# A change to a kernel

A Trainium2 kernel in raw Bass. Each change is traced through the code before it is run; then its result is given, and at the end why.

## The inputs

From the reference program:

~~~python
kernel_name = 'mk_sandwich_d1_jaxref_r8_b5ac5e'
~~~

The reference program's inputs, by name, type and shape:

~~~text
L0_attn_x: float32 [8, 256, 128]
L0_attn_Wq: float32 [128, 128]
L0_attn_bq: float32 [128]
L0_attn_Wk: float32 [128, 128]
L0_attn_bk: float32 [128]
L0_attn_Wv: float32 [128, 128]
L0_attn_bv: float32 [128]
L0_attn_q_conv: float32 [128, 4]
L0_attn_k_conv: float32 [128, 4]
L0_attn_v_conv: float32 [128, 4]
L0_attn_Wa: float32 [128, 16]
L0_attn_ba: float32 [16]
L0_attn_Wb: float32 [128, 16]
L0_attn_bb: float32 [16]
L0_attn_Wg: float32 [128, 128]
L0_attn_bg: float32 [128]
L0_attn_gn_scale: float32 [128]
L0_attn_gn_bias: float32 [128]
L0_attn_Wo: float32 [128, 128]
L0_attn_bo: float32 [128]
L0_ffn_norm_weight: float32 [128]
L0_ffn_router_weight: float32 [8, 128]
L0_ffn_gate_up_weight: float32 [8, 704, 128]
L0_ffn_down_weight: float32 [8, 128, 352]
L0_ffn_residual_alpha: float32 []
~~~

## The kernel

This version passes the check below. Parts that the changes do not touch are left out, as marked.

~~~python
import concourse.bass as bass
from concourse import mybir
from contextlib import ExitStack
F32 = mybir.dt.float32
I32 = mybir.dt.int32
BF16 = mybir.dt.bfloat16
ALU = mybir.AluOpType
ACT = mybir.ActivationFunctionType
AX = mybir.AxisListType
P = 128
B, S = 8, 256
H, D = 16, 8
NE, HID = 8, 352
C = 8
NH = 2
SH = S // NH
CH = SH // C
NC = S // C
T = B * S // P
G = 4
TG = T // G
N = TG * P
KW = 4
PAD = S + KW - 1
LN_EPS, GN_EPS, RMS_EPS, QK_EPS = 1e-5, 1e-5, 1e-6, 1e-6
HC = [(0, 128), (128, 128), (256, 96)]
NLOW = C * (C - 1) // 2
LOW = [sum(C - 1 - k for k in range(i)) for i in range(C)]
DB = 32
NB = S // DB
CB = DB // C
SLOTS = D + C
RING = 4
DL = D // 2
ROUND = 1.5 * 2 ** 23
NT = (B * S * 2 + NE * (P - 1)) // P
RG = 8
SLOTS_DVE = [1, 3, 5, 7, 8, 9, 10, 11, 12]
class Steps:
    def __init__(self, eng, sem):
        self.eng, self.sem, self.n = eng, sem, 0
    def step(self, ins):
        ins.then_inc(self.sem, 1)
        self.n = self.n + 1
    def link(self, ins):
        self.step(ins)
        self.eng.wait_ge(self.sem, self.n)
    def wait(self):
        self.eng.wait_ge(self.sem, self.n)
def group(g):
    return g // 2, TG * (g % 2)
def out_product(eng, slots, s, n, qn, states, us, aq_low, aq_diag, signal):
    dst = slots[:, s].rearrange("p (c r) d -> p r c d", r=C)
    c0, c1 = n * CB, (n + 1) * CB
# ... lines 55 to 72 left out
def build(nc, x, Wq, bq, Wk, bk, Wv, bv, q_conv, k_conv, v_conv, Wa, ba, Wb, bb, Wg, bg,
          gn_scale, gn_bias, Wo, bo, norm_w, router_t, gu_t, down_t, res_alpha, conv_rows, head_mask, batch_mask, out):
    ctx = ExitStack()
    with ctx:
        def sb(name, shape):
            return ctx.enter_context(nc.sbuf_tensor(name, shape, F32))
        def sem(name):
            return ctx.enter_context(nc.semaphore(name))
        qkv_d = nc.dram_tensor("qkv_scratch", [NH, 3, B, P, SH], F32, kind="Internal").ap()
        ab_d = nc.dram_tensor("ab_scratch", [NH, 2, B, H, SH], F32, kind="Internal").ap()
        o_d = nc.dram_tensor("o_scratch", [NB, B, P, DB], F32, kind="Internal").ap()
        nm_d = nc.dram_tensor("expert_inputs", [B * S, P], F32, kind="Internal").ap()
        y_d = nc.dram_tensor("expert_rows", [2 * B * S + NT * P, P], F32, kind="Internal").ap()
        w_proj = sb("w_proj", [P, 4, P])
# ... lines 87 to 92 left out
        bias_qkvg = sb("bias_qkvg", [P, 4])
# ... lines 94 to 98 left out
        zeros = sb("zeros", [P, P])
        ident = sb("ident", [P, P])
        h_mask = sb("h_mask", [P, P])
        b_mask = sb("b_mask", [P, B])
        mhalf = sb("mhalf", [P, TG])
        ranks = sb("ranks", [P, NE])
        x_all = sb("x_all", [P, T, P])
        x_bh = x_all[:, :, :].rearrange("p (b h) f -> p b h f", h=NH)
        xn = sb("xn", [P, 2, TG, P])
        x_pad = sb("x_pad", [P, B, PAD])
        gateT = sb("gateT", [P, B, S])
        qs = sb("qs", [P, 2, 3, TG, P])
        ab_sb = sb("ab_sb", [2 * H, B, SH])
        raw = sb("raw", [P, NH, 3, D, SH])
        ab_bh = sb("ab_bh", [P, NH, 2, SH])
        kn = sb("kn", [P, S, D])
        qn = sb("qn", [P, S, D])
        wx = sb("wx", [P, S, D])
        us = sb("us", [P, S, D])
        ring = sb("ring", [P, 2 * RING * C * D * (D + 1)])
# ... lines 119 to 121 left out
        slots_buf = sb("slots_buf", [P, 8192])
        slots = slots_buf[:, 0:SLOTS * DB * D].rearrange("p (s t d) -> p s t d", s=SLOTS, t=DB)
        ss = sb("ss", [P, 2, SH])
        rn = sb("rn", [P, 2, SH])
        gram = sb("gram", [P, NLOW, CH])
        aq_low = sb("aq_low", [P, NLOW, NC])
        aq_diag = sb("aq_diag", [P, C, NC])
        dec = sb("dec", [P, NLOW, NC])
        gc = sb("gc", [P, C, NC])
        gc_neg = sb("gc_neg", [P, C, CH])
        tail = sb("tail", [P, C - 1, CH])
        stats = sb("stats", [P, T, 6])
# ... lines 134 to 146 stand in the diff
        past_no = sb("past_no", [P, NT])
# ... lines 148 to 154 stand in the diff
        weight = sb("weight", [P, T, 2])
        slot_f = sb("slot_f", [P, T, 2])
        tile_ei = ctx.enter_context(nc.sbuf_tensor("tile_ei", [P, NT + 1], I32))
        tile_of = sb("tile_of", [P, T, 2])
        row_of = sb("row_of", [P, T, 2])
        dest_f = sb("dest_f", [P, NT])
        src_f = sb("src_f", [P, NT])
        dest = ctx.enter_context(nc.sbuf_tensor("dest", [P, NT], I32))
# ... lines 163 to 177 stand in the diff
        gu_w = raw[:, :, :, :, :].rearrange("p a w d t -> p (a w d t)")[:, 0:NE * 2 * HID].rearrange("p (e n) -> p e n", e=NE)
        down_w = ring[:, 0:NE * 3 * P].rearrange("p (e j n) -> p e j n", e=NE, j=3)
        gT = slots_buf[:, SLOTS * DB * D:SLOTS * DB * D + B * S].rearrange("p (n b t) -> p n b t", n=NB, b=B)
        yT = wx[:, :, :].rearrange("p t d -> p (t d)").rearrange("p (b t) -> p b t", b=B)
        h_all = kn[:, :, :].rearrange("p t d -> p (t d)").rearrange("p (i f) -> p i f", i=T)
        nm = qs[:, :, :, :, :].rearrange("p a w j t -> p (a w j t)")[:, 0:T * P].rearrange("p (i f) -> p i f", i=T)
# ... lines 184 to 186 left out
        FT = 2 * T
# ... lines 188 to 201 left out
        banks = ctx.enter_context(nc.psum_tensor("banks", [P, 8, N], F32))
# ... lines 203 to 207 left out
        ab_out = [sem(f"ab_out{h}") for h in range(NH)]
        raw_in = [sem(f"raw_in{h}") for h in range(NH)]
        v_in = [sem(f"v_in{h}") for h in range(NH)]
        ab_in = [sem(f"ab_in{h}") for h in range(NH)]
        og_out = [sem(f"og_out{n}") for n in range(NB)]
        gT_in = sem("gT_in")
        out_done = sem("out_done")
        vec, pool_s, act_s = sem("vec_steps"), sem("pool_steps"), sem("act_steps")
        const_ready, tap_ready, biases_ready = sem("const_ready"), sem("tap_ready"), sem("biases_ready")
# ... lines 217 to 225 stand in the diff
        ring_ready, carry_ready, scan = sem("ring_ready"), sem("carry_ready"), sem("scan_steps")
        slots_pool, slots_dve, slots_used = sem("slots_pool"), sem("slots_dve"), sem("slots_used")
        og_sum, og_sq = sem("og_sum"), sem("og_sq")
        gn_var, gn_rstd, gn_ready, gn_psum, gn_coef = (sem("gn_var"), sem("gn_rstd"), sem("gn_ready"), sem("gn_psum"),
# ... lines 230 to 236 stand in the diff
        one_tile_ready, numbers_ready = sem("one_tile_ready"), sem("numbers_ready")
        row_hot_ready, rows_psum = sem("row_hot_ready"), sem("rows_psum")
        src_ready, dest_ready, number_ready = sem("src_ready"), sem("dest_ready"), sem("number_ready")
# ... lines 240 to 251 left out
        def _(sp):
            for g in range(G):
                h, b0 = group(g)
# ... lines 255 to 273 left out
            for g in range(G):
                h, b0 = group(g)
                for w in range(3):
                    sp.wait_ge(silu_ready, 3 * g + w + 1)
                    sp.dma_start(qkv_d[h, w, b0:b0 + TG].rearrange("b p t -> p b t"),
                                 qs[:, g % 2, w, :, :]).then_inc(qs_out[g], 16)
                if g % 2:
                    sp.wait_ge(qs_out[g - 1], 3 * 16)
                    sp.wait_ge(qs_out[g], 3 * 16)
                    for w in (0, 1):
                        sp.dma_start(raw[:, h, w, :, :], qkv_d[h, w].rearrange("b (h d) t -> (b h) d t", h=H)
                                     ).then_inc(raw_in[h], 16)
                    sp.dma_start(raw[:, h, 2, :, :], qkv_d[h, 2].rearrange("b (h d) t -> (b h) d t", h=H)
# ... lines 287 to 297 stand in the diff
                sp.wait_ge(xn_ready, (G + g + 1) * TG)
                sp.dma_start(nm_d.rearrange("(i p) f -> p i f", p=P)[:, g * TG:(g + 1) * TG],
                             nm[:, g * TG:(g + 1) * TG, :]).then_inc(nm_out, 16)
            for k in range(2):
                sp.wait_ge(y_out[k], 16 * ((NT + 1 - k) // 2))
# ... lines 303 to 305 left out
            for g in range(G):
                sp.wait_ge(result_ready, g + 1)
                sp.dma_start(out.rearrange("(i p) f -> p i f", p=P)[:, g * TG:(g + 1) * TG, :],
                             x_all[:, g * TG:(g + 1) * TG, :]).then_inc(out_done, 16)
            sp.wait_ge(out_done, G * 16)
        @block.scalar
        def _(act):
# ... lines 313 to 315 left out
            for i, v in enumerate((bq, bk, bv, bg)):
                act.dma_start(bias_qkvg[:, i:i + 1], col(v)).then_inc(w_bias, 16)
            act.dma_start(bias_ab[0:H, :], col(ba)).then_inc(w_bias, 16)
# ... lines 319 to 330 stand in the diff
                               banks[:, 6, 0:NLOW * CH].rearrange("p (m c) -> p m c", m=NLOW)).then_inc(aq_moved, 1)
                nc.scalar.copy(aq_diag[:, :, h * CH:(h + 1) * CH],
                               banks[:, 7, 0:C * CH].rearrange("p (m c) -> p m c", m=C)).then_inc(aq_moved, 1)
            def pad(g):
                h, b0 = group(g)
                act.wait_ge(xT_psum, g + 1)
                nc.scalar.copy(x_pad[:, b0:b0 + TG, KW - 1 + h * SH:KW - 1 + (h + 1) * SH],
                               banks[:, 0, :].rearrange("p (b t) -> p b t", b=TG)).then_inc(xnT_ready, 1)
# ... lines 339 to 342 left out
            for g in range(G):
                h, b0 = group(g)
                if 0 < g < G - 1:
                    pad(g + 1)
# ... lines 347 to 362 stand in the diff
                                     ACT.Identity, bias=bias_ab[:, 0:1]).then_inc(ab_moved, 1)
                if g % 2:
                    act.wait_ge(ab_moved, g + 1)
                    nc.scalar.activation(ab_sb[:, :, :], ab_sb[:, :, :], ACT.Sigmoid).then_inc(ab_sig, 1)
                    act.wait_ge(ab_sig, h + 1)
# ... lines 368 to 375 stand in the diff
            act.wait_ge(decay_ready, NH)
            act.wait_ge(u_ready, NH)
            with act.Fori(0, NC // (2 * RING)) as it:
                for k in range(2 * RING):
                    if k % RING == 0:
                        act.wait_ge(scan, it * (8 * 2 * RING) + (8 * max(k - RING, 0) + 2 if k else 1))
                        nc.scalar.copy(ws[:, k:k + RING, :, :, D].rearrange("p c r d -> p (c r) d"),
                                       us[:, bass.ds(it * (2 * RING * C) + k * C, RING * C), :]).then_inc(ring_ready, 1)
# ... lines 384 to 397 left out
            for b in range(B):
                nc.scalar.activation(yT[:, b, :].rearrange("p (n t) -> p n t", n=NB), gT[:, :, b, :], ACT.Identity,
                                     scale=gn_ab[:, 0, b:b + 1], bias=gn_ab[:, 1, b:b + 1]).then_inc(y_aff, 1)
            for g in range(G):
# ... lines 402 to 404 left out
                for j in range(TG):
                    i = g * TG + j
                    nc.scalar.activation(xn[:, g % 2, j, :], banks[:, 4 + g, j * P:(j + 1) * P], ACT.Identity,
                                         scale=rstd[:, i:i + 1], bias=shift[:, i:i + 1]).then_inc(ln_ready, 1)
            act.wait_ge(w_in, N_W * 16)
            for g in range(G):
# ... lines 411 to 418 stand in the diff
                    act.wait_ge(gu_psum, j - 1)
                nc.scalar.activation(xgT[:, k, :], banks[:, 7 * k, 0:P], ACT.Copy,
                                     scale=normw_sb[:, 0:1]).then_inc(xgT_ready, 1)
            def gate(j, k, first=False):
# ... lines 423 to 425 left out
                nc.scalar.activation(hidden[:, k, :], banks[:, 1 + k, 0:3 * P], ACT.Silu).then_inc(gate_done, 1)
# ... lines 427 to 459 left out
        def _(pool):
            own = Steps(pool, pool_s)
            gp = nc.gpsimd
            own.step(gp.memset(mhalf[:, :], -0.5))
            own.link(gp.memset(ident[:, :], 0.0))
            gp.affine_select(out=ident[:, :], in_=ident[:, :], compare_op=ALU.not_equal, fill=1.0, base=0,
                             pattern=[[-1, P]], channel_multiplier=1).then_inc(const_ready, 1)
            gp.memset(x_pad[:, :, 0:KW - 1], 0.0).then_inc(const_ready, 1)
            def root(n):
                pool.wait_ge(var_ready, n + 1)
                k = (n % G) * TG
                gp.tensor_tensor(rstd[:, k:k + TG], mv[:, k:k + TG, 1], mhalf[:, :], ALU.pow).then_inc(rstd_ready, 1)
            root(0)
            root(1)
            gp.memset(states[:, 0, 0:D * DL], 0.0).then_inc(scan, 1)
            gp.memset(states[:, 0, D * DL:D * D], 0.0).then_inc(scan, 1)
# ... lines 476 to 481 stand in the diff
                    allow_small_or_imprecise_dtypes=True).then_inc(const_ready, 1)
            gp.iota(column_no[:, :, :], pattern=[[2 * P, T], [0, 2]], base=2 * P, channel_multiplier=0,
                    allow_small_or_imprecise_dtypes=True).then_inc(tables_ready, 1)
            gp.iota(in_column[:, :, :], pattern=[[0, T], [1, 2]], base=0, channel_multiplier=2,
# ... lines 486 to 490 left out
            own.wait()
            gp.affine_select(out=l_tri[:, :], in_=l_tri[:, :], compare_op=ALU.is_gt, fill=0.0, base=0,
                             pattern=[[1, P]], channel_multiplier=-1).then_inc(const_ready, 1)
            k4 = kn[:, :, :].rearrange("p (c r) e -> p r c e", r=C)
            q4 = qn[:, :, :].rearrange("p (c r) e -> p r c e", r=C)
            for h in range(NH):
                c0, c1 = h * CH, (h + 1) * CH
                pool.wait_ge(ab_out[h], 32)
# ... lines 499 to 504 stand in the diff
                own.wait()
                for i in range(C - 3, -1, -1):
                    n = C - 2 - i
                    own.link(gp.tensor_tensor(dec[:, LOW[i] + 1:LOW[i] + 1 + n, c0:c1],
                                              dec[:, LOW[i + 1]:LOW[i + 1] + n, c0:c1],
                                              al[:, i + 1:i + 2, :].broadcast_to([P, n, CH]), ALU.mult))
                gp.tensor_tensor(gc[:, 1:C, c0:c1], dec[:, 0:C - 1, c0:c1],
                                 al[:, 0:1, :].broadcast_to([P, C - 1, CH]), ALU.mult).then_inc(decay_ready, 1)
                pool.wait_ge(kq_ready, 2 * (h + 1))
                if h:
                    pool.wait_ge(qk_psum, h)
                for i in range(C - 1):
                    n = C - 1 - i
                    gp.tensor_tensor(qk[:, LOW[i]:LOW[i] + n], q4[:, i + 1:C, c0:c1],
                                     k4[:, i:i + 1, c0:c1].broadcast_to([P, n, CH, D]), ALU.mult).then_inc(qk_ready, 1)
                gp.tensor_tensor(qk[:, NLOW:NLOW + C], q4[:, :, c0:c1], k4[:, :, c0:c1], ALU.mult).then_inc(qk_ready, 1)
                for i in range(C - 1):
# ... lines 522 to 528 stand in the diff
                                 gc[:, :, c0:c1].unsqueeze(3).broadcast_to([P, C, CH, D]), ALU.mult).then_inc(qg_ready, 1)
                pool.wait_ge(kd_ready, h + 1)
            for h in range(NH):
                c0, c1 = h * CH, (h + 1) * CH
                pool.wait_ge(aq_moved, 2 * (h + 1))
                gp.tensor_tensor(aq_low[:, :, c0:c1], aq_low[:, :, c0:c1], dec[:, :, c0:c1], ALU.mult).then_inc(aq_ready, 1)
            pool.wait_ge(qk_psum, NH)
            for i in range(1, C):
                own.step(gp.memset(slots[:, D + i].rearrange("p (c r) d -> p c r d", r=C)[:, :, 0:i], 0.0))
            own.wait()
            pool.wait_ge(qg_ready, NH)
            pool.wait_ge(aq_ready, NH)
            for n in range(NB):
                pool.wait_ge(scan, 8 * CB * (n + 1) + 2)
                for s in range(SLOTS):
# ... lines 544 to 547 left out
                    out_product(gp, slots, s, n, qn, states, us, aq_low, aq_diag, slots_pool)
            pool.wait_ge(gn_var, 1)
            gp.tensor_tensor(gn_s[:, 4:5], gn_s[:, 3:4], mhalf[:, 0:1], ALU.pow).then_inc(gn_rstd, 1)
# ... lines 551 to 561 stand in the diff
                             column_no[:, :, :].rearrange("p i k -> p (i k)").unsqueeze(2).broadcast_to([P, FT, NT]),
                             ALU.mult).then_inc(numbers_ready, 1)
            pool.wait_ge(nm_out, G * 16)
# ... lines 565 to 579 left out
            for g in range(G):
                root(3 * G + g)
        @block.vector
        def _(dve):
# ... lines 584 to 596 stand in the diff
                roots[0] += 1
                dve.wait_ge(rstd_ready, roots[0])
            def scale_shift(g):
                await_root()
                k = slice(g * TG, (g + 1) * TG)
                v.scalar_tensor_tensor(shift[:, k], mv[:, k, 0], -1.0, rstd[:, k], ALU.mult, ALU.mult).then_inc(shift_ready, 1)
# ... lines 603 to 605 left out
            for j in range(TG):
                v.tensor_scalar(xn[:, 0, j, :], x_bh[:, j, 0, :], mv[:, j, 0:1], rstd[:, j:j + 1],
                                ALU.subtract, ALU.mult).then_inc(xn_ready, 1)
# ... lines 609 to 618 left out
            def ln_in(g):
                h, b0 = group(g)
# ... lines 621 to 625 left out
                    dve.wait_ge(xT_psum, g - 1)
                for j in range(TG):
                    v.tensor_scalar(xn[:, g % 2, j, :], x_bh[:, b0 + j, h, :], mv[:, k + j, 0:1], rstd[:, k + j:k + j + 1],
# ... lines 629 to 635 stand in the diff
                                        ALU.subtract).then_inc(edge_ready, 1)
            ln_in(1)
            edges(0)
# ... lines 639 to 641 left out
            k4 = kn[:, :, :].rearrange("p (c r) e -> p r c e", r=C)
            w4 = wx[:, :, :].rearrange("p (c r) e -> p r c e", r=C)
            u4 = us[:, :, :].rearrange("p (c r) e -> p r c e", r=C)
# ... lines 645 to 680 stand in the diff
                    tw = w_tmp[:, 0:n * CH * D].rearrange("p (r c e) -> p r c e", r=n, c=CH)
                    tu = u_tmp[:, 0:n * CH * D].rearrange("p (r c e) -> p r c e", r=n, c=CH)
                    own.step(v.tensor_tensor(tw, m, w4[:, i:i + 1, c0:c1].broadcast_to([P, n, CH, D]), ALU.mult))
                    own.step(v.tensor_tensor(tu, m, u4[:, i:i + 1, c0:c1].broadcast_to([P, n, CH, D]), ALU.mult))
# ... lines 685 to 687 left out
                    ins = v.tensor_tensor(u4[:, i + 1:C, c0:c1], u4[:, i + 1:C, c0:c1], tu, ALU.subtract)
                    if i < C - 2:
                        own.link(ins)
                    else:
                        ins.then_inc(u_ready, 1)
# ... lines 693 to 752 left out
            for b in range(B):
                dve.wait_ge(y_aff, b + 1)
                v.tensor_tensor(yT[:, b, :], yT[:, b, :], gateT[:, b, :], ALU.mult).then_inc(y_ready, 1)
# ... lines 756 to 762 left out
            scale_shift(G - 1)
            for g in range(G):
                tl = slice(g * TG, (g + 1) * TG)
# ... lines 766 to 810 stand in the diff
            own.link(v.tensor_tensor_scan(flat(incl), all_ones[:, :], total, 0.0, ALU.mult, ALU.add))
            own.link(v.tensor_tensor(flat(place), flat(incl), total, ALU.subtract))
            start, count, tiles, first, shift_e, last = (r_e[:, k, :] for k in range(6))
            own.step(v.tensor_copy(start, place[:, :, 0, 0]))
            own.step(v.tensor_tensor(count, incl[:, :, T - 1, 1], place[:, :, 0, 0], ALU.subtract))
            own.wait()
# ... lines 817 to 832 left out
            v.scalar_tensor_tensor(row_of[:, :, :], tile_of[:, :, :], -float(P), slot_f[:, :, :],
                                   ALU.mult, ALU.add).then_inc(at_ready, 2)
# ... lines 835 to 837 left out
            v.tensor_tensor(tile_one, tile_no[:, 0:NT].unsqueeze(1).broadcast_to(wide),
                            flat_ik(tile_of).unsqueeze(2).broadcast_to(wide), ALU.is_equal).then_inc(one_tile_ready, 1)
            for q in range(4):
                c0, c1 = q * FT // 4, (q + 1) * FT // 4
                v.tensor_tensor(row_hot[:, c0:c1, :], col_no[:, :].unsqueeze(1).broadcast_to([P, c1 - c0, P]),
                                flat_ik(row_of)[:, c0:c1].unsqueeze(2).broadcast_to([P, c1 - c0, P]),
                                ALU.is_equal).then_inc(row_hot_ready, 1)
                if q == 0:
# ... lines 846 to 857 stand in the diff
            own.link(v.tensor_scalar(tile_e[:, :], tile_e[:, :], NE - 1.0, None, ALU.min))
            own.link(v.tensor_copy(tile_ei[:, :], tile_e[:, :]))
            def expert(j):
                return dve.value_load(tile_ei[0:1, bass.ds(j, 1)], min_val=0, max_val=NE - 1)
            dve.wait_ge(rows_psum, 1)
            v.tensor_copy(dest_f[:, :], banks[:, 7, 0:NT]).then_inc(number_ready, 1)
            dve.wait_ge(number_ready, 1)
            v.tensor_tensor(dest_f[:, :], dest_f[:, :], banks[:, 7, NT:2 * NT], ALU.add).then_inc(number_ready, 1)
# ... lines 866 to 902 left out
            e_last = expert(NT - 1)
            hide(NT - 2, 1)
# ... lines 905 to 912 stand in the diff
                        i = g * TG + j
                        own.step(v.scalar_tensor_tensor(h_all[:, i, :], y_in[g][:, j, k, :], weight[:, i, k:k + 1],
                                                        h_all[:, i, :], ALU.mult, ALU.add))
                    own.wait()
# ... lines 917 to 921 left out
            for g in range(G):
                tl = slice(g * TG, (g + 1) * TG)
# ... lines 924 to 926 left out
        def _(pe):
            mm = nc.tensor.matmul
            pe.wait_ge(const_ready, 2)
            def transpose(g):
# ... lines 931 to 933 left out
                for j in range(TG):
                    ins = nc.tensor.transpose(banks[:, 0, j * P:(j + 1) * P], xn[:, g % 2, j, :], ident[:, :])
                ins.then_inc(xT_psum, 1)
            def sum_qk(h):
# ... lines 938 to 940 left out
                for m0, m1, bank in ((0, NLOW, 6), (NLOW, NLOW + C, 7)):
                    for e in range(D):
                        ins = mm(banks[:, bank, 0:(m1 - m0) * CH], ident[:, :], qk[:, m0:m1, :, e],
# ... lines 944 to 946 left out
            for g in range(G):
                h, b0 = group(g)
                pe.wait_ge(xnT_ready, g + 1)
                for w in range(3):
# ... lines 951 to 953 left out
                    if g:
                        pe.wait_ge(silu_ready, 3 * (g - 1) + w + 1)
                    for k in range(KW):
                        ins = mm(banks[:, 1 + w, :], w_tap[:, w, k, :],
                                 x_pad[:, b0:b0 + TG, k + h * SH:k + (h + 1) * SH], start=(k == 0), stop=(k == KW - 1))
                    ins.then_inc(proj_psum, 1)
                rhs = x_pad[:, b0:b0 + TG, KW - 1 + h * SH:KW - 1 + (h + 1) * SH]
# ... lines 961 to 977 stand in the diff
                    if n == NB - 1 and s in SLOTS_DVE:
                        by_dve += products(s)
# ... lines 980 to 986 left out
            pe.wait_ge(gate_ready, G)
# ... lines 988 to 993 left out
            for g in range(G):
                for j in range(TG):
                    i = g * TG + j
                    pe.wait_ge(y_ready, i // NH + 1)
                    dst = banks[:, 4 + g, j * P:(j + 1) * P]
                    ins = mm(dst, yT[:, i // NH, (i % NH) * P:(i % NH + 1) * P], w_o[:, :], start=True, stop=True)
                ins.then_inc(wo_psum, 1)
            for g in range(G):
                pe.wait_ge(xn_ready, (G + g + 1) * TG)
                for j in range(TG):
                    ins = nc.tensor.transpose(banks[:, g, j * P:(j + 1) * P], nm[:, g * TG + j, :], ident[:, :])
                ins.then_inc(xT_psum, 1)
            pe.wait_ge(xnT_ready, 2 * G)
            for i in range(T):
# ... lines 1008 to 1020 stand in the diff
                if c % (FT // 4) == 0:
                    pe.wait_ge(row_hot_ready, c // (FT // 4) + 1)
                ins = mm(banks[:, 7, 0:2 * NT], row_hot[:, c, :], tile_hot[:, c].rearrange("p w t -> p (w t)"),
                         start=(c == 0), stop=(c == FT - 1))
            ins.then_inc(rows_psum, 1)
            def turn(j, k, slot, loads, first=False):
# ... lines 1027 to 1029 left out
                nc.tensor.transpose(banks[:, 7 * k, 0:P], xg[:, slot, :], ident[:, :]).then_inc(xgT_psum, 1)
            def gate_up(j, k, first=False):
# ... lines 1032 to 1036 left out
                for bank, at in ((1 + k, 0), (3 + k, HID)):
                    for q, (h0, m) in enumerate(HC):
                        ins = mm(banks[0:m, bank, q * P:(q + 1) * P], gu_cur[:, k, at + h0:at + h0 + m], rhs,
                                 start=True, stop=True)
                ins.then_inc(gu_psum, 1)
            def down(j, k, first=False):
# ... lines 1043 to 1046 left out
                for q, (_, m) in enumerate(HC):
                    ins = mm(banks[:, 5 + k, 0:P], hidden[0:m, k, q * P:(q + 1) * P], down_cur[0:m, k, q, :],
# ... lines 1049 to 1106 left out
~~~

## The check

Each version is built for the chip and then run in the instruction-level simulator with its race detector on. The run must end, and the outputs must be finite and agree with the reference within bounds. A version can fail by a data race, a semaphore race, a deadlock, NaN or inf, wrong values, a read of memory that it has not written, or a refusal by the build. The simulator fills memory that was never written with NaN and refuses most reads of bytes that still belong to an earlier tile. The race detector takes semaphore waits and drains, with what follows from them, as order. Queue order serves between TensorE's matmuls and transposes, except in the row-tile case below; on another engine it does not order a compute instruction's write after an earlier compute instruction's read, whatever the distance. It also counts as data races, when nothing orders them, two engines on one PSUM bank and 32-partition quadrant, reads included; two matmuls from different row tiles of one tiling mode into one bank and quadrant; and two Pool instructions in which different Q7 cores both read or both write the same 16 partitions, the cores being counted from each operand's start partition. A wait on an engine's compute instruction covers its earlier compute instructions. Most reads of SBUF or PSUM bytes last written under another tensor's name are refused, padding included.

## Change 1, to the kernel above

~~~diff
--- before.py
+++ after.py
@@ -134,13 +134,15 @@
         mv = sb("mv", [P, T, 2])
         rstd = sb("rstd", [P, T])
         shift = sb("shift", [P, T])
-        rms = sb("rms", [P, T])
+        spread = sb("spread", [P, 2, T])
+        factor = sb("factor", [P, 2, T])
         gn_part = sb("gn_part", [P, 2, NB])
         gn_s = sb("gn_s", [P, 8])
         gn_rhs = sb("gn_rhs", [P, 2, B])
         gn_ab = sb("gn_ab", [P, 2, B])
-        l_tri = sb("l_tri", [P, P])
+        l_tri = ctx.enter_context(nc.sbuf_tensor("l_tri", [P, P], BF16))
         all_ones = sb("all_ones", [P, 2 * P])
+        ones_16 = ctx.enter_context(nc.sbuf_tensor("ones_16", [P, P], BF16))
         col_no = sb("col_no", [P, P])
         column_no = sb("column_no", [P, T, 2])
         in_column = sb("in_column", [P, T, 2])
@@ -148,7 +150,7 @@
         tile_e = sb("tile_e", [P, NT + 1])
         tile_no = col_no[:, 0:NT + 1]
         tile_cmp = sb("tile_cmp", [P, NT + 1, NE])
-        onehot = sb("onehot", [P, NE, T, 2])
+        onehot = ctx.enter_context(nc.sbuf_tensor("onehot", [P, NE, T, 2], BF16))
         incl = sb("incl", [P, NE, T, 2])
         place = sb("place", [P, NE, T, 2])
         r_e = sb("r_e", [P, 6, NE])
@@ -163,15 +165,16 @@
         src = ctx.enter_context(nc.sbuf_tensor("src", [P, NT], I32))
         r_a = sb("r_a", [P, T, NE])
         r_b = sb("r_b", [P, T, NE])
-        r_one = sb("r_one", [P, T, NE])
-        r_two = sb("r_two", [P, T, NE])
+        r_c = sb("r_c", [P, T, NE])
+        r_p = sb("r_p", [P, T, NE])
         r_s = sb("r_s", [P, 6, T])
         conv_r = slots_buf[:, 0:3 * KW * P].rearrange("p (w k f) -> p w k f", w=3, k=KW)
-        square = ring[:, 0:2 * D * SH]
+        QK = (NLOW + C) * CH * D
+        square = slots_buf[:, QK:QK + 2 * D * SH]
         kk = ring[:, 0:NLOW * CH * D].rearrange("p (m c e) -> p m c e", m=NLOW, c=CH)
         TMP = (C - 1) * CH * D
         w_tmp, u_tmp = ring[:, 0:TMP], ring[:, TMP:2 * TMP]
-        qk = slots_buf[:, 0:(NLOW + C) * CH * D].rearrange("p (m c e) -> p m c e", m=NLOW + C, c=CH)
+        qk = slots_buf[:, 0:QK].rearrange("p (m c e) -> p m c e", m=NLOW + C, c=CH)
         og = qs[:, :, :, :, :].rearrange("p a w j t -> p (a w j t)")[:, 0:S * D].rearrange(
             "p (n d t) -> p n d t", n=NB, d=D)
         sq_dump = xn[:, :, :, :].rearrange("p a j t -> p a (j t)")
@@ -217,9 +220,11 @@
         var_ready, rstd_ready = sem("var_ready"), sem("rstd_ready")
         xn_ready, xT_psum, xnT_ready = sem("xn_ready"), sem("xT_psum"), sem("xnT_ready")
         proj_psum, edge_ready, silu_ready = sem("proj_psum"), sem("edge_ready"), sem("silu_ready")
+        gate_psum, gram_psum, kk_ready = sem("gate_psum"), sem("gram_psum"), sem("kk_ready")
+        v_scaled, gram_used = sem("v_scaled"), sem("gram_used")
         gate_ready, ab_moved, ab_sig = sem("gate_ready"), sem("ab_moved"), sem("ab_sig")
         sq_ready, ss_ready, root_ready = sem("sq_ready"), sem("ss_ready"), sem("root_ready")
-        kq_ready, gram_ready = sem("kq_ready"), sem("gram_ready")
+        kq_ready = sem("kq_ready")
         decay_ready, kd_ready, qg_ready = sem("decay_ready"), sem("kd_ready"), sem("qg_ready")
         qk_ready, qk_psum, aq_moved = sem("qk_ready"), sem("qk_psum"), sem("aq_moved")
         u_ready, aq_ready, ln_used = sem("u_ready"), sem("aq_ready"), sem("ln_used")
@@ -230,7 +235,7 @@
                                                        sem("gn_coef"))
         y_aff, y_ready, wo_psum = sem("y_aff"), sem("y_ready"), sem("wo_psum")
         shift_ready, ln_ready = sem("shift_ready"), sem("ln_ready")
-        rms_in, rms_ready = sem("rms_in"), sem("rms_ready")
+        h_ready = sem("h_ready")
         logit_psum, exp_in, exp_done = sem("logit_psum"), sem("exp_in"), sem("exp_done")
         onehot_ready, rank_psum, tables_ready = sem("onehot_ready"), sem("rank_psum"), sem("tables_ready")
         nm_out, at_ready, tile_hot_ready = sem("nm_out"), sem("at_ready"), sem("tile_hot_ready")
@@ -287,11 +292,16 @@
                                  ).then_inc(v_in[h], 16)
             sp.wait_ge(u_ready, NH)
             sp.dma_start(gu_w, gu_t).then_inc(gu_in, 16)
+            def back(n):
+                sp.wait_ge(og_out[n], 16)
+                sp.dma_start(gT[:, n], o_d[n].rearrange("b p t -> p b t")).then_inc(gT_in, 16)
             for n in range(NB):
                 sp.wait_ge(og_sum, n + 1)
                 sp.dma_start(o_d[n].rearrange("b (h d) t -> (b h) d t", h=H), og[:, n]).then_inc(og_out[n], 16)
-                sp.wait_ge(og_out[n], 16)
-                sp.dma_start(gT[:, n], o_d[n].rearrange("b p t -> p b t")).then_inc(gT_in, 16)
+                if n >= 2:
+                    back(n - 2)
+            back(NB - 2)
+            back(NB - 1)
             for q, (h0, m) in enumerate(HC):
                 sp.dma_start(down_w[0:m, :, q, :], down_t[:, h0:h0 + m, :].rearrange("e p n -> p e n")).then_inc(down_in, 16)
             for g in range(G):
@@ -319,12 +329,13 @@
             act.dma_start(bias_ab[H:2 * H, :], col(bb)).then_inc(w_bias, 16)
             def squares(h):
                 act.wait_ge(raw_in[h], 2 * 16)
-                if h:
-                    act.wait_ge(u_ready, h)
                 nc.scalar.activation(square, raw[:, h, 0:2].rearrange("p w d t -> p (w d t)"),
                                      ACT.Square).then_inc(sq_ready, 1)
                 act.wait_ge(ss_ready, h + 1)
-                nc.scalar.activation(rn[:, :, :], ss[:, :, :], ACT.Sqrt).then_inc(root_ready, 1)
+                if h:
+                    act.wait_ge(kq_ready, 2 * h)
+                nc.scalar.activation(rn[:, :, :].rearrange("p w t -> p (w t)"), banks[:, 3, 0:2 * SH] if h else
+                                     ss[:, :, :].rearrange("p w t -> p (w t)"), ACT.Sqrt).then_inc(root_ready, 1)
             def move_aq(h):
                 act.wait_ge(qk_psum, h + 1)
                 nc.scalar.copy(aq_low[:, :, h * CH:(h + 1) * CH],
@@ -347,16 +358,14 @@
                 if g >= 2:
                     act.wait_ge(qs_out[g - 2], 3 * 16)
                 for w in range(3):
-                    act.wait_ge(proj_psum, 5 * g + w + 1)
+                    act.wait_ge(proj_psum, 4 * g + w + 1)
                     if h == 0:
                         act.wait_ge(edge_ready, (3 * g + w + 1) * (KW - 1))
                     nc.scalar.activation(qs[:, g % 2, w].rearrange("p j t -> p (j t)"), banks[:, 1 + w, :], ACT.Silu,
                                          bias=conv_b[:, w, KW - 1:KW]).then_inc(silu_ready, 1)
-                act.wait_ge(proj_psum, 5 * g + 4)
-                nc.scalar.activation(gateT[:, b0:b0 + TG, h * SH:(h + 1) * SH],
-                                     banks[:, 4, :].rearrange("p (b t) -> p b t", b=TG), ACT.Silu,
-                                     bias=bias_qkvg[:, 3:4]).then_inc(gate_ready, 1)
-                act.wait_ge(proj_psum, 5 * g + 5)
+                    if g == 2 and w == 1:
+                        squares(0)
+                act.wait_ge(proj_psum, 4 * g + 4)
                 if g == 2:
                     act.wait_ge(ab_out[0], 32)
                 nc.scalar.activation(ab_sb[:, b0:b0 + TG, :], banks[0:2 * H, 5, :].rearrange("p (b t) -> p b t", b=TG),
@@ -368,8 +377,12 @@
                     for k in range(2):
                         act.dma_start(ab_d[h, k].rearrange("b h t -> h b t"),
                                       ab_sb[k * H:(k + 1) * H, :, :]).then_inc(ab_out[h], 16)
-                if g == 2:
-                    squares(0)
+            for g in range(G):
+                h, b0 = group(g)
+                act.wait_ge(gate_psum, g + 1)
+                nc.scalar.activation(gateT[:, b0:b0 + TG, h * SH:(h + 1) * SH],
+                                     banks[:, 4 + g % 2, :].rearrange("p (b t) -> p b t", b=TG), ACT.Silu,
+                                     bias=bias_qkvg[:, 3:4]).then_inc(gate_ready, 1)
             squares(1)
             for h in range(NH):
                 move_aq(h)
@@ -411,8 +424,9 @@
                 act.wait_ge(xT_psum, G + g + 1)
                 nc.scalar.activation(xnT[:, g * N:(g + 1) * N], banks[:, g, :], ACT.Copy,
                                      scale=normw_sb[:, 0:1]).then_inc(xnT_ready, 1)
-            act.wait_ge(exp_in, 1)
-            nc.scalar.activation(r_b[:, :, :], r_a[:, :, :], ACT.Exp).then_inc(exp_done, 1)
+            act.wait_ge(exp_in, 2)
+            nc.scalar.activation(r_p[:, :, :], r_c[:, :, :], ACT.Exp).then_inc(exp_done, 1)
+            nc.scalar.activation(r_s[:, 3, :], r_s[:, 2, :], ACT.Exp).then_inc(exp_done, 1)
             def rows(j, k, first=False):
                 act.wait_ge(xgT_psum, j + 1)
                 if not first:
@@ -476,6 +490,7 @@
             gp.iota(ranks[:, :], pattern=[[-1, NE]], base=NE, channel_multiplier=0,
                     allow_small_or_imprecise_dtypes=True).then_inc(const_ready, 1)
             gp.memset(all_ones[:, :], 1.0).then_inc(const_ready, 1)
+            gp.memset(ones_16[:, :], 1.0).then_inc(const_ready, 1)
             own.step(gp.memset(zeros[:, :], 0.0))
             own.step(gp.memset(l_tri[:, :], 1.0))
             gp.iota(col_no[:, :], pattern=[[1, P]], base=0, channel_multiplier=0,
@@ -499,6 +514,9 @@
                 pool.dma_start(ab_bh[:, h, :, :], ab_d[h].rearrange("k b h t -> (b h) k t")).then_inc(ab_in[h], 16)
                 pool.wait_ge(ab_in[h], 16)
                 al = ab_bh[:, h, 0, :].rearrange("p (c r) -> p r c", r=C)
+                pool.wait_ge(v_in[h], 16)
+                gp.tensor_tensor(us[:, h * SH:(h + 1) * SH, :].rearrange("p t d -> p d t"), raw[:, h, 2],
+                                 ab_bh[:, h, 1:2, :].broadcast_to([P, D, SH]), ALU.mult).then_inc(v_scaled, 1)
                 for i in range(C - 1):
                     own.step(gp.tensor_copy(dec[:, LOW[i], c0:c1], al[:, i + 1, :]))
                 own.step(gp.tensor_copy(gc[:, 0, c0:c1], al[:, 0, :]))
@@ -522,7 +540,7 @@
                     own.step(gp.tensor_copy(tail[:, i, :], dec[:, LOW[i] + C - 2 - i, c0:c1]))
                 own.wait()
                 pool.wait_ge(qk_ready, C * (h + 1))
-                pool.wait_ge(gram_ready, h + 1)
+                pool.wait_ge(kk_ready, (C - 1) * (h + 1))
                 gp.tensor_tensor(k4[:, 0:C - 1, c0:c1], k4[:, 0:C - 1, c0:c1],
                                  tail[:, :, :].unsqueeze(3).broadcast_to([P, C - 1, CH, D]), ALU.mult).then_inc(kd_ready, 1)
                 gp.tensor_tensor(q4[:, :, c0:c1], q4[:, :, c0:c1],
@@ -551,11 +569,14 @@
             for g in range(G):
                 root(G + g)
             for g in range(G):
-                root(2 * G + g)
-            for g in range(G):
-                pool.wait_ge(rms_in, g + 1)
+                pool.wait_ge(var_ready, 2 * G + g + 1)
                 k = g * TG
-                gp.tensor_tensor(rms[:, k:k + TG], rms[:, k:k + TG], mhalf[:, :], ALU.pow).then_inc(rms_ready, 1)
+                gp.tensor_tensor(factor[:, :, k:k + TG], spread[:, :, k:k + TG],
+                                 mhalf[:, :].unsqueeze(1).broadcast_to([P, 2, TG]), ALU.pow).then_inc(rstd_ready, 1)
+            pool.wait_ge(rstd_ready, 3 * G)
+            for i in range(T):
+                gp.tensor_scalar(h_all[:, i, :], x_all[:, i, :], mv[:, i, 0:1], factor[:, 0, i:i + 1],
+                                 ALU.subtract, ALU.mult).then_inc(h_ready, 1)
             pool.wait_ge(tables_ready, 3)
             pool.wait_ge(one_tile_ready, 1)
             gp.tensor_tensor(tile_hot[:, :, 0, :], tile_one,
@@ -584,13 +605,15 @@
             own = Steps(dve, vec)
             v = nc.vector
             roots = [0]
-            def statistics(g, src):
+            def moments(g, src):
                 for j in range(TG):
                     own.step(v.bn_stats(stats[:, g * TG + j, :], src(j)))
                 own.wait()
                 for j in range(TG):
                     own.step(v.bn_aggr(mv[:, g * TG + j, :], stats[:, g * TG + j, :]))
                 own.wait()
+            def statistics(g, src):
+                moments(g, src)
                 k = slice(g * TG, (g + 1) * TG)
                 v.tensor_scalar(mv[:, k, 1], mv[:, k, 1], LN_EPS, None, ALU.add).then_inc(var_ready, 1)
             def await_root():
@@ -629,7 +652,7 @@
                                     ALU.subtract, ALU.mult).then_inc(xn_ready, 1)
             def edges(g):
                 for w in range(3):
-                    dve.wait_ge(proj_psum, 5 * g + w + 1)
+                    dve.wait_ge(proj_psum, 4 * g + w + 1)
                     for t in range(KW - 1):
                         col = banks[:, 1 + w, :].rearrange("p (b t) -> p b t", b=TG)[:, :, t]
                         v.tensor_scalar(col, col, conv_b[:, w, KW - 2 - t:KW - 1 - t], None,
@@ -645,36 +668,38 @@
             for h in range(NH):
                 c0, c1 = h * CH, (h + 1) * CH
                 t0, t1 = h * SH, (h + 1) * SH
-                dve.wait_ge(sq_ready, h + 1)
-                v.tensor_reduce(ss[:, :, :], square.rearrange("p (w d t) -> p w t d", w=2, d=D),
-                                AX.X, ALU.add).then_inc(ss_ready, 1)
-                dve.wait_ge(ab_in[h], 16)
-                dve.wait_ge(v_in[h], 16)
-                be_t = ab_bh[:, h, 1:2, :]
-                own.step(v.tensor_tensor(us[:, t0:t1, :].rearrange("p t d -> p d t"), raw[:, h, 2],
-                                         be_t.broadcast_to([P, D, SH]), ALU.mult))
+                if h == 0:
+                    dve.wait_ge(sq_ready, 1)
+                    v.tensor_reduce(ss[:, :, :], square.rearrange("p (w d t) -> p w t d", w=2, d=D),
+                                    AX.X, ALU.add).then_inc(ss_ready, 1)
                 dve.wait_ge(root_ready, h + 1)
                 own.link(v.tensor_scalar(rn[:, :, :], rn[:, :, :], QK_EPS, None, ALU.add))
                 own.link(v.reciprocal(rn[:, :, :], rn[:, :, :]))
-                for w, dst in ((1, kn), (0, qn)):
+                def normed(w, dst):
                     v.tensor_tensor(dst[:, t0:t1, :].rearrange("p t d -> p d t"), raw[:, h, w],
                                     rn[:, w:w + 1, :].broadcast_to([P, D, SH]), ALU.mult).then_inc(kq_ready, 1)
-                dve.wait_ge(kq_ready, 2 * (h + 1))
+                normed(1, kn)
+                dve.wait_ge(kq_ready, 2 * h + 1)
+                dve.wait_ge(ab_in[h], 16)
                 be = ab_bh[:, h, 1, :]
                 own.link(v.tensor_tensor(wx[:, t0:t1, :], kn[:, t0:t1, :], be.unsqueeze(2).broadcast_to([P, SH, D]), ALU.mult))
                 for i in range(C - 1):
                     n = C - 1 - i
-                    own.step(v.tensor_tensor(kk[:, LOW[i]:LOW[i] + n], w4[:, i + 1:C, c0:c1],
-                                             k4[:, i:i + 1, c0:c1].broadcast_to([P, n, CH, D]), ALU.mult))
-                own.wait()
-                v.tensor_reduce(gram[:, :, :], kk, AX.X, ALU.add).then_inc(gram_ready, 1)
-                dve.wait_ge(gram_ready, h + 1)
+                    v.tensor_tensor(kk[:, LOW[i]:LOW[i] + n], w4[:, i + 1:C, c0:c1],
+                                    k4[:, i:i + 1, c0:c1].broadcast_to([P, n, CH, D]), ALU.mult).then_inc(kk_ready, 1)
+                normed(0, qn)
                 dve.wait_ge(decay_ready, h + 1)
                 own.step(v.tensor_scalar(gc_neg[:, :, :], gc[:, :, c0:c1], -1.0, None, ALU.mult))
-                own.step(v.tensor_tensor(gram[:, :, :], gram[:, :, :], dec[:, :, c0:c1], ALU.mult))
                 own.wait()
-                own.link(v.tensor_tensor(w4[:, :, c0:c1], w4[:, :, c0:c1],
+                dve.wait_ge(kk_ready, (C - 1) * (h + 1))
+                own.step(v.tensor_tensor(w4[:, :, c0:c1], w4[:, :, c0:c1],
                                          gc_neg[:, :, :].unsqueeze(3).broadcast_to([P, C, CH, D]), ALU.mult))
+                dve.wait_ge(gram_psum, h + 1)
+                v.tensor_tensor(gram[:, :, :], banks[:, 0, 0:NLOW * CH].rearrange("p (m c) -> p m c", m=NLOW),
+                                dec[:, :, c0:c1], ALU.mult).then_inc(gram_used, 1)
+                dve.wait_ge(gram_used, h + 1)
+                own.wait()
+                dve.wait_ge(v_scaled, h + 1)
                 for i in range(C - 1):
                     n = C - 1 - i
                     m = gram[:, LOW[i]:LOW[i] + n, :].unsqueeze(3).broadcast_to([P, n, CH, D])
@@ -766,45 +791,35 @@
                 dve.wait_ge(ln_ready, (g + 1) * TG)
                 v.tensor_tensor(x_all[:, tl, :], x_all[:, tl, :], xn[:, g % 2], ALU.add).then_inc(ln_used, 1)
                 dve.wait_ge(ln_used, g + 1)
-                statistics(g, lambda j: x_all[:, g * TG + j, :])
-            for g in range(G):
+                moments(g, lambda j: x_all[:, g * TG + j, :])
                 k = slice(g * TG, (g + 1) * TG)
+                own.step(v.tensor_scalar(spread[:, 0, k], mv[:, k, 1], LN_EPS, None, ALU.add))
+                own.wait()
+                v.tensor_scalar(spread[:, 1, k], mv[:, k, 1], 1.0 + RMS_EPS, LN_EPS * RMS_EPS, ALU.mult,
+                                ALU.add).then_inc(var_ready, 1)
+            for g in range(G):
                 await_root()
-                own.link(v.tensor_tensor(rms[:, k], rstd[:, k], rstd[:, k], ALU.mult))
-                own.link(v.scalar_tensor_tensor(rms[:, k], mv[:, k, 1], -LN_EPS, rms[:, k], ALU.add, ALU.mult))
-                v.tensor_scalar(rms[:, k], rms[:, k], RMS_EPS, None, ALU.add).then_inc(rms_in, 1)
                 for j in range(TG):
                     i = g * TG + j
-                    own.step(v.tensor_scalar(h_all[:, i, :], x_all[:, i, :], mv[:, i, 0:1], rstd[:, i:i + 1],
-                                             ALU.subtract, ALU.mult))
-            own.wait()
-            for g in range(G):
-                dve.wait_ge(rms_ready, g + 1)
-                for j in range(TG):
-                    i = g * TG + j
-                    v.tensor_scalar(nm[:, i, :], h_all[:, i, :], rms[:, i:i + 1], None, ALU.mult).then_inc(xn_ready, 1)
+                    v.tensor_scalar(nm[:, i, :], x_all[:, i, :], mv[:, i, 0:1], factor[:, 1, i:i + 1],
+                                    ALU.subtract, ALU.mult).then_inc(xn_ready, 1)
             dve.wait_ge(logit_psum, 1)
-            dve.wait_ge(const_ready, 6)
+            dve.wait_ge(const_ready, 7)
             lg = banks[:, 4, 0:T * NE].rearrange("p (i e) -> p i e", e=NE)
             bc = lambda k: r_s[:, k, :].unsqueeze(2).broadcast_to([P, T, NE])
-            own.link(v.tensor_reduce(r_s[:, 0, :], lg, AX.X, ALU.max))
-            v.tensor_tensor(r_a[:, :, :], lg, bc(0), ALU.subtract).then_inc(exp_in, 1)
-            dve.wait_ge(exp_done, 1)
-            own.link(v.tensor_reduce(r_s[:, 1, :], r_b[:, :, :], AX.X, ALU.add))
-            own.link(v.reciprocal(r_s[:, 1, :], r_s[:, 1, :]))
-            own.link(v.tensor_tensor(r_b[:, :, :], r_b[:, :, :], bc(1), ALU.mult))
-            for one, k in ((r_one, 2), (r_two, 3)):
-                own.link(v.tensor_reduce(r_s[:, k, :], r_b[:, :, :], AX.X, ALU.max))
-                own.link(v.tensor_tensor(r_a[:, :, :], r_b[:, :, :], bc(k), ALU.is_equal))
+            chosen = lambda k: onehot[:, :, :, k].rearrange("p e i -> p i e")
+            for k, scores in ((0, lg), (1, r_b[:, :, :])):
+                own.link(v.tensor_reduce(r_s[:, k, :], scores, AX.X, ALU.max))
+                own.link(v.tensor_tensor(r_a[:, :, :], scores, bc(k), ALU.is_equal))
                 own.link(v.tensor_tensor(r_a[:, :, :], r_a[:, :, :],
                                          ranks[:, :].unsqueeze(1).broadcast_to([P, T, NE]), ALU.mult))
                 own.link(v.tensor_reduce(r_s[:, 4, :], r_a[:, :, :], AX.X, ALU.max))
-                own.step(v.tensor_tensor(one[:, :, :], r_a[:, :, :], bc(4), ALU.is_equal))
-                v.tensor_tensor(onehot[:, :, :, k - 2].rearrange("p e i -> p i e"), r_a[:, :, :], bc(4),
-                                ALU.is_equal).then_inc(onehot_ready, 1)
-                dve.wait_ge(onehot_ready, k - 1)
-                if k == 2:
-                    own.link(v.scalar_tensor_tensor(r_b[:, :, :], one[:, :, :], -2.0, r_b[:, :, :], ALU.mult, ALU.add))
+                v.tensor_tensor(chosen(k), r_a[:, :, :], bc(4), ALU.is_equal).then_inc(onehot_ready, 1)
+                dve.wait_ge(onehot_ready, k + 1)
+                if k == 0:
+                    own.link(v.scalar_tensor_tensor(r_b[:, :, :], chosen(0), -3e38, lg, ALU.mult, ALU.add))
+            v.tensor_tensor(r_c[:, :, :], lg, bc(0), ALU.subtract).then_inc(exp_in, 1)
+            v.tensor_tensor(r_s[:, 2, :], r_s[:, 1, :], r_s[:, 0, :], ALU.subtract).then_inc(exp_in, 1)
             flat = lambda a: a[:, :, :, :].rearrange("p e i k -> p (e i k)")
             dve.wait_ge(rank_psum, 1)
             prefix, total = banks[:, 5, 0:2 * P], banks[:, 6, 0:2 * P]
@@ -846,12 +861,16 @@
                     dve.wait_ge(one_tile_ready, 1)
                     v.tensor_tensor(tile_hot[:, :, 1, :], tile_one, flat_ik(in_column).unsqueeze(2).broadcast_to(wide),
                                     ALU.mult).then_inc(tile_hot_ready, 1)
-            own.link(v.tensor_tensor(r_s[:, 4, :], r_s[:, 2, :], r_s[:, 3, :], ALU.add))
+            dve.wait_ge(exp_done, 2)
+            own.link(v.tensor_reduce(r_s[:, 5, :], r_p[:, :, :], AX.X, ALU.add))
+            own.link(v.reciprocal(r_s[:, 5, :], r_s[:, 5, :]))
+            own.link(v.tensor_tensor(r_s[:, 3, :], r_s[:, 3, :], r_s[:, 5, :], ALU.mult))
+            own.link(v.tensor_tensor(r_s[:, 4, :], r_s[:, 5, :], r_s[:, 3, :], ALU.add))
             own.link(v.reciprocal(r_s[:, 4, :], r_s[:, 4, :]))
             own.link(v.tensor_scalar(alpha_sb[:, :], alpha_sb[:, :], -0.5, 2.0, ALU.max, ALU.min))
             own.link(v.tensor_scalar(r_s[:, 4, :], r_s[:, 4, :], alpha_sb[:, 0:1], None, ALU.mult))
-            for k in (2, 3):
-                own.step(v.tensor_tensor(weight[:, :, k - 2], r_s[:, k, :], r_s[:, 4, :], ALU.mult))
+            for k, probability in ((0, 5), (1, 3)):
+                own.step(v.tensor_tensor(weight[:, :, k], r_s[:, probability, :], r_s[:, 4, :], ALU.mult))
             own.link(v.tensor_tensor(tile_cmp[:, :, :], tile_no[:, :].unsqueeze(2).broadcast_to([P, NT + 1, NE]),
                                      last.unsqueeze(1).broadcast_to([P, NT + 1, NE]), ALU.is_ge))
             own.link(v.tensor_reduce(tile_e[:, :], tile_cmp[:, :, :], AX.X, ALU.add))
@@ -905,8 +924,8 @@
             dve.wait_ge(down_psum, NT - 2)
             copy_down(NT - 1, 0, e_last)
             hide(NT - 1, 0)
-            for g in range(G):
-                tl = slice(g * TG, (g + 1) * TG)
+            dve.wait_ge(h_ready, T)
+            for g in range(G):
                 dve.wait_ge(y_back[g], 16)
                 for k in range(2):
                     for j in range(TG):
@@ -961,17 +980,43 @@
                 if g == 0:
                     pe.wait_ge(w_early, N_EARLY * 16)
                 else:
-                    pe.wait_ge(gate_ready, g)
                     pe.wait_ge(ab_moved, g)
-                mm(banks[:, 4, :], w_proj[:, 3, :], rhs, start=True, stop=True).then_inc(proj_psum, 1)
                 mm(banks[0:2 * H, 5, :], w_ab[:, :], rhs, start=True, stop=True).then_inc(proj_psum, 1)
+            def sum_gram(h):
+                for i0, i1 in ((0, 1), (1, 2), (2, C - 1)):
+                    pe.wait_ge(kk_ready, h * (C - 1) + i1)
+                    m0, m1 = LOW[i0], LOW[i1 - 1] + C - i1
+                    for e in range(D):
+                        ins = mm(banks[:, 0, m0 * CH:m1 * CH], ident[:, :], kk[:, m0:m1, :, e],
+                                 start=(e == 0), stop=(e == D - 1))
+                ins.then_inc(gram_psum, 1)
+            pe.wait_ge(xnT_ready, G)
+            sum_gram(0)
+            for g in range(G):
+                h, b0 = group(g)
+                if g < 2:
+                    pe.wait_ge(ab_moved, G)
+                else:
+                    pe.wait_ge(gate_ready, g - 1)
+                mm(banks[:, 4 + g % 2, :], w_proj[:, 3, :],
+                   x_pad[:, b0:b0 + TG, KW - 1 + h * SH:KW - 1 + (h + 1) * SH], start=True, stop=True).then_inc(gate_psum, 1)
+            pe.wait_ge(sq_ready, NH)
+            pe.wait_ge(silu_ready, 3 * G)
+            for d in range(D):
+                ins = mm(banks[:, 3, 0:2 * SH], ident[:, :],
+                         square.rearrange("p (w d t) -> p w d t", w=2, d=D)[:, :, d, :], start=(d == 0), stop=(d == D - 1))
+            ins.then_inc(ss_ready, 1)
             sum_qk(0)
+            pe.wait_ge(gram_used, 1)
+            sum_gram(1)
             sum_qk(1)
             pe.wait_ge(silu_ready, 3 * G)
             pe.wait_ge(xnT_ready, G)
             pe.wait_ge(gate_ready, G)
             pe.wait_ge(ab_moved, G)
             pe.wait_ge(aq_moved, 2 * NH)
+            pe.wait_ge(gram_used, NH)
+            pe.wait_ge(root_ready, NH)
             by_pool, by_dve = 0, 0
             for n in range(NB):
                 for s in range(SLOTS):
@@ -1008,13 +1053,14 @@
                 ins = mm(banks[:, 4, i * NE:(i + 1) * NE], xnT[:, i * P:(i + 1) * P], w_router[:, :], start=True, stop=True)
             ins.then_inc(logit_psum, 1)
             pe.wait_ge(onehot_ready, 2)
-            pe.wait_ge(const_ready, 6)
+            pe.wait_ge(const_ready, 7)
             oh = onehot[:, :, :, :].rearrange("p e i k -> p (e i k)")
             mm(banks[:, 5, 0:2 * P], l_tri[:, :], oh, start=True, stop=True)
-            mm(banks[:, 6, 0:2 * P], all_ones[:, 0:P], oh, start=True, stop=True).then_inc(rank_psum, 1)
+            mm(banks[:, 6, 0:2 * P], ones_16[:, :], oh, start=True, stop=True).then_inc(rank_psum, 1)
+            pe.wait_ge(exp_in, 1)
             for k in range(2):
                 for bank in (1 + k, 3 + k):
-                    mm(banks[:, bank, 0:3 * P], zeros[:, :], oh[:, 0:1].broadcast_to([P, 3 * P]), start=True, stop=True)
+                    mm(banks[:, bank, 0:3 * P], zeros[:, :], ident[:, 0:1].broadcast_to([P, 3 * P]), start=True, stop=True)
             pe.wait_ge(tile_hot_ready, 1)
             pe.wait_ge(numbers_ready, 1)
             for c in range(FT):
~~~

### Trace

1. The diff in order, by hunk.
   - Tiles: `rms` goes. `spread`/`factor` [P,2,T] and `ones_16` arrive. `l_tri` and `onehot` become BF16.
   - `r_one`/`r_two` become `r_c`/`r_p`. `square` moves from `ring` to `slots_buf` at `QK`.
   - Semaphores: `gate_psum`, `gram_psum`, `kk_ready`, `v_scaled`, `gram_used`, `h_ready` are added. `gram_ready`, `rms_in`, `rms_ready` go.
   - SP: `back(n)` lags two trips.
   - ACT: `squares`, `proj_psum` strides, a later gate loop, and two Exps.
   - Pool: `ones_16` memset, `us` scaling, `kk_ready` wait, `factor` powers, `h_all`.
   - DVE: `moments`, the h loop, `nm` from `x_all`, top-2 on logits, weights, `h_ready` wait.
   - PE: gate matmuls moved; `sum_gram` on bank 0; sum of squares on bank 3; bf16 ranks; zero matmuls from `ident`.

2. Space and overlays. NLOW=28, C=8, CH=16, D=8, so QK=36*16*8=4608 and `square` is [4608,6656) of 8192. `conv_r` ends at 1536 and `qk` at 4608, so neither overlaps. `gT` is [4096,6144) and overlaps `square`. It is written after `og_out`, which follows the scan, `u_ready` and `root_ready` 2, all after PE's read of `square`. In bytes per partition, the tiles add 512 for `spread`/`factor` and 256 for `ones_16`, and lose 64, 256 and 512, so the total shrinks.

3. `proj_psum` now gets 3+1 increments a trip. ACT waits `4 * g + w + 1` and `4 * g + 4`, and `edges` uses 4g+w+1. For g=0 the values are 1,2,3 and 4; for g=3 they are 13,14,15 and 16. They agree.

4. Can `squares(0)` inside g=2, w=1 hang ACT? It needs `raw_in[0]`, which SP issues after g=1's silu outputs, already done. `pad(3)` precedes it. Then `ss_ready` 1 needs DVE in its h loop. The printed work before that loop is `ln_in` and `edges`, and `edges` concerns the h=0 groups, whose `proj_psum` values reach at most 7. Lines 639-641 are left out; nothing printed makes them need ACT after this point. No cycle shows.

5. `ss_ready` has two incrementers: DVE for h=0 and PE for h=1. PE first waits `sq_ready` 2. ACT produces that only after passing `ss_ready` 1, so the increments are ordered. The second `square` write also follows that wait, closing the WAR against the DVE reduce. `rn` is rewritten after `kq_ready` 2, meaning both h=0 products have read it.

6. Banks. Bank 3: PE waits `silu_ready` 12 before summing squares into 256 columns; ACT reads it after `ss_ready` 2; the output phase waits `root_ready` 2. Bank 0: `xnT_ready` G covers the last ACT copy. Gates alternate banks 4 and 5. g=0 and 1 wait `ab_moved` 4, g=2 waits `gate_ready` 1 and g=3 waits 2. Every reuse follows its reader.

7. `sum_gram`: LOW=[0,7,13,18,22,25,27,28]. Ranges are m 0-7, 7-13 and 13-28; columns 0-112, 112-208 and 208-448. Could a later `start` break an earlier group? By the Trainium skill's PSUM page, `first_mm` clears bits over the bank but not data. Each group finishes before the next starts and the columns are disjoint, so the sums stay. Its waits are kk 1, 2, 7 and then 8, 9, 14.

8. The wait `u_ready` left `squares(1)`. Who now orders h=1 `kk` writes in `ring` after h=0 reads of `w_tmp`/`u_tmp`? DVE's next `own.link` on `rn` is issued after the final h=0 subtraction. A wait on an engine's compute instruction covers its earlier compute instructions, and `kk` comes after it. PE's h=0 `kk` reads precede `gram_psum` 1, awaited before the temporaries are written. This closes.

9. Rest of the h loop. `w4` is scaled after `kk_ready` 7 or 14 and after `gc_neg`'s `own.wait`. `gram` from bank 0 times `dec` follows `gram_psum` and `decay_ready`. PE's second gram waits `gram_used` 1. `us` is written by Pool after `ab_in` and `v_in`, and DVE waits `v_scaled`. Pool overwrites `k4` only after all 7 `kk` products, and `q4` after `qk_ready`. `gu_w` over `raw` waits `u_ready` 2, which includes `v_scaled`.

10. Cycle check for h=1. ACT's gates need PE's `sum_gram(0)` first, which needs DVE's `kk` only. Then `sq_ready` 2 lets PE give `ss_ready` 2 before `sum_qk(0)`, so DVE h=1 does not await Pool's qk work. Pool h=1 awaits `qk_psum` 1, given before `sum_gram(1)`. The chain advances.

11. SP's `back`: trips n=2..7 return 0..5, then 6 and 7. Each waits its own `og_out[n]`, and eight increments remain on `gT_in`. The reader's wait is left out; the total is unchanged.

12. Normalisation. `spread[1]` is var(1+r)+eps*r. The product of LN and RMS factors is exactly its power -0.5. Pool waits `var_ready` 9..12 and writes `factor`; its own wait `rstd_ready` 12 covers factor before `h_all`. DVE overwrites `mv` and `x_all` only after `h_ready` 16. `h_all` lies on `kn`, whose scan readers precede the awaited `var_ready`. Pool operands are all SBUF. `nm` still gives 16 `xn_ready` increments.

13. Router. `chosen(0)` times -3e38 plus a logit is finite and removes the first choice. STT has one PSUM input, legal by the Trainium skill's PSUM page. `r_s` 0 and 1 hold the maxima. p1 is 1/sum and p2 is exp(m2-m1)/sum, giving the same weights. Does PE erase logits in bank 4 early? `pe.wait_ge(exp_in, 1)` follows the last logit read. ACT awaits `exp_in` 2, DVE awaits `exp_done` 2.

14. BF16: ones and zeros are exact; both rank matmuls pair bf16 with bf16, and the zero matmul pairs fp32 with fp32. `const_ready` gains one, and both waits become 7. Any use of `onehot` in 817-832 is left out; no printed line stores counts in it.

15. Weighing: no printed line shows a fault. The riskiest new access is the h=1 `kk` write over `ring` without the old `u_ready` wait, closed by the later `own.link` on `rn`. Left-out uses of `onehot` remain a small risk. The forecast is a pass.

Verdict before the run: it passes the check (chance of passing: 84 in 100).

### Result

The version passed the check.

## Why change 1 passed

A near version failed with a data race:

~~~text
PsumBankConflict: PSUM bank conflict (core 0): PE WRITE(banks) and the earlier DVE READ(banks) both use PSUM bank 4, partitions 0-31, and nothing orders them: the earlier instruction is DVE instruction #567 and engine PE is only synchronized with DVE instructions through #566.
Prior Instruction I-2427 : DVE TensorTensor wait:S[onehot_ready]>=2 out=[dt.float32@r_c_set:[[128, 128], [1, 128]]] in=[dt.float32@banks_set+2048:[[4096, 128], [1, 128]], dt.float32@r_s_set:[[96, 128], [1, 16], [0, 8]]] op=AluOpType.subtract  update:S[exp_in]++1
[cut]
~~~

From that version to this one:

~~~diff
--- before.py
+++ after.py
@@ -1058,4 +1058,5 @@
             mm(banks[:, 5, 0:2 * P], l_tri[:, :], oh, start=True, stop=True)
             mm(banks[:, 6, 0:2 * P], ones_16[:, :], oh, start=True, stop=True).then_inc(rank_psum, 1)
+            pe.wait_ge(exp_in, 1)
             for k in range(2):
                 for bank in (1 + k, 3 + k):
~~~

The change moves the last read of the logits. Before it, `v.tensor_tensor(r_a[:, :, :], lg, bc(0), ALU.subtract)` ran ahead of both `onehot_ready` increments, and the later scores came from `r_b` in SBUF. PE's `pe.wait_ge(onehot_ready, 2)` therefore covered every read of bank 4.

Now `v.tensor_tensor(r_c[:, :, :], lg, bc(0), ALU.subtract).then_inc(exp_in, 1)` comes after the second increment. The zeroing loop `for bank in (1 + k, 3 + k)` writes bank 4 at k=1. The new `pe.wait_ge(exp_in, 1)` holds PE until that subtraction has completed.

The near version lacks only this line. Its message names the pair's banks and the reader: a PE write and DVE's TensorTensor into `r_c_set`, reading `banks_set+2048`, which is 4*512, bank 4. PE was synchronized with DVE only through #566; the read is #567 and itself waits for `onehot_ready` 2. The message does not print the PE instruction; it is likely the `zeros` matmul at k=1.

The deciding rule is the check's: two engines on one PSUM bank and quadrant need an order, reads included. The Trainium skill's PSUM page describes the same collision as a hardware error; a chip run is not run.

The trace in hindsight. The forecast was right. Step 13 decided it, naming the bank 4 hazard and closing it with `pe.wait_ge(exp_in, 1)`.

Step 2 is false in "add 512 for `spread`/`factor`": each is 2*16*4 = 128 bytes, 256 together, so the total still shrinks.

Step 10 is false in "DVE h=1 does not await Pool's qk work": DVE waits `decay_ready` 2, which Pool gives in trip 1, after its h=0 qk products. No cycle follows, since that comes before Pool's `qk_psum` 1 wait.

Steps 4, 11 and 14 leaned on left-out lines; the result settles their doubts for this simulator run, the unseen uses of `onehot` included.

To carry over. When a reordering moves a PSUM read past the increment that another engine awaits before rewriting that bank, find the bank's new last reader and check that semaphore waits and drains, with what follows from them, order the writer after it, as a wait for an increment made by it or by a later compute instruction of its engine does.
